# LSTM kernel: two per-step semaphores dropped, input scaling and input transposes spread over other steps, startup reordered

A Trainium2 kernel in raw Bass, reviewed for correctness before it was run.

## The reference

~~~python
import numpy as np
import jax
import jax.numpy as jnp
def _softmax(x, axis=-1):
    return jax.nn.softmax(x, axis=axis)
def _gelu(x):
    return jax.nn.gelu(x, approximate=True)
def _silu(x):
    return jax.nn.silu(x)
def _sigmoid(x):
    return jax.nn.sigmoid(x)
def _layernorm(x, axis=-1, eps=1e-05):
    m = jnp.mean(x, axis=axis, keepdims=True)
    v = jnp.var(x, axis=axis, keepdims=True)
    return (x - m) / jnp.sqrt(v + eps)
def _scatter_add(tgt, idx, src, axis=0):
    return tgt.at[idx].add(src)
def _segment_sum(src, seg, n):
    return jax.ops.segment_sum(src, seg, n)
kernel_name = 'mk_cond_resid_d1_seqx_r2_e607f8'
def setup_inputs(seed: int=0):
    np.random.seed(seed)
    _w = jnp.asarray
    def _rec_inputs():
        import jax
        import jax.numpy as jnp
        _rk = jax.random.key(seed)
        x = -0.000125 + 0.9999 * jax.random.normal(jax.random.fold_in(_rk, 1), (32, 128, 512), jnp.float32)
        _lenS = 128 - jax.random.randint(jax.random.fold_in(_rk, 7), (32,), 0, max(1, 128 // 4) + 1, jnp.int32)
        _lenS2 = 128 - jax.random.randint(jax.random.fold_in(_rk, 8), (32,), 0, max(1, 128 // 4) + 1, jnp.int32)
        cond_1024 = -0.00493535 + 1.00056 * jax.random.normal(jax.random.fold_in(_rk, 11), (32, 512), jnp.float32)
        return (x, cond_1024)
    x, cond_1024 = _rec_inputs()
    def _L0_cond_setup():
        import jax, jax.numpy as jnp
        import numpy as np
        import math
        N, T, D, H = (64, 256, 512, 512)
        key = jax.random.key(seed)
        k1, k2, k3, k4 = jax.random.split(key, 4)
        x = jax.random.normal(k1, (N, T, D), dtype=jnp.float32)
        h0 = jax.random.normal(k2, (N, H), dtype=jnp.float32)
        Wx = jax.random.normal(k3, (D, 4 * H), dtype=jnp.float32) / math.sqrt(D)
        Wh = jax.random.normal(k4, (H, 4 * H), dtype=jnp.float32) / math.sqrt(H)
        b = jnp.zeros((4 * H,), dtype=jnp.float32)
        return {'x': x, 'h0': h0, 'Wx': Wx, 'Wh': Wh, 'b': b}
    _L0_cond_all = _L0_cond_setup()
    _L0_cond_in = {k: v for k, v in _L0_cond_all.items() if k in ('Wx', 'Wh', 'b')}
    del _L0_cond_all
    return {'x': x, 'cond_1024': cond_1024, 'L0_cond_Wx': _L0_cond_in['Wx'], 'L0_cond_Wh': _L0_cond_in['Wh'], 'L0_cond_b': _L0_cond_in['b']}
def reference(x, cond_1024, L0_cond_Wx, L0_cond_Wh, L0_cond_b):
    import jax
    import jax.numpy as jnp
    def _L0_cond_ref(x, h0, Wx, Wh, b):
        import jax, jax.numpy as jnp
        import numpy as np
        import math
        N, T, D, H = (64, 256, 512, 512)
        Hdim = h0.shape[1]
        xW = jnp.einsum('ntd,dg->ntg', x, Wx) + b
        def step(carry, xw_t):
            prev_h, prev_c = carry
            a = xw_t + prev_h @ Wh
            i = jax.nn.sigmoid(a[:, :Hdim])
            f = jax.nn.sigmoid(a[:, Hdim:2 * Hdim])
            o = jax.nn.sigmoid(a[:, 2 * Hdim:3 * Hdim])
            g = jnp.tanh(a[:, 3 * Hdim:])
            next_c = f * prev_c + i * g
            next_h = o * jnp.tanh(next_c)
            return ((next_h, next_c), next_h)
        c0 = jnp.zeros_like(h0)
        _, hs = jax.lax.scan(step, (h0, c0), jnp.swapaxes(xW, 0, 1))
        return jnp.swapaxes(hs, 0, 1)
    x = x + _L0_cond_ref(x, cond_1024, L0_cond_Wx, L0_cond_Wh, L0_cond_b)
    return x
_drawn_inputs = setup_inputs
def setup_inputs(seed=0):
    import zlib
    import numpy as np
    out = dict(_drawn_inputs(seed))
    spreads = {'L0_cond_b': (0.0, 0.1)}
    factors = {'cond_1024': 3.314}
    for name, (base, spread) in spreads.items():
        noise = np.random.default_rng([zlib.crc32(name.encode()), seed]).standard_normal(out[name].shape)
        drawn = base * np.exp(spread * noise) if base else spread * noise
        out[name] = jnp.asarray(drawn.astype(out[name].dtype))
    for name, factor in factors.items():
        out[name] = (out[name] * factor).astype(out[name].dtype)
    return out
~~~

## The kernel before

This version passed the check below.

~~~python
import concourse.bass as bass
from concourse import mybir
from contextlib import ExitStack
F32 = mybir.dt.float32
F16 = mybir.dt.float16
I32 = mybir.dt.int32
ALU = mybir.AluOpType
ACT = mybir.ActivationFunctionType
AX = mybir.AxisListType.X
P = 128
Q = 32
TB = 4
RING = 8
BANKS = 4
AHEAD_PRODUCT = 6
AHEAD_TURN = 2
AHEAD_SPLIT = 3
AHEAD_LOAD = 4
HEAD = 14
H_SCALE = float(2 ** HEAD)
TINY = 2.0 ** -60
ONE_EXP = 1 << 23
HI, LO = 0, 1
OUT_FREE = 16
H_FREE = 2
PRODUCTS = ((HI, HI), (HI, LO), (LO, HI))
def lstm_kernel(nc: bass.Bass, x: bass.AP, h0: bass.AP, wx: bass.AP, wh: bass.AP, bias: bass.AP,
                out: bass.AP):
    B, T, D = x.shape
    H = h0.shape[1]
    G = wx.shape[1] // H
    K = D // P
    J = H // P
    M = P // Q
    GC = G * P
    NBLK = T // TB
    LOOPS = (NBLK - AHEAD_LOAD) // 2
    assert B == Q and D == H and J * B == P and TB * B == P and G == 4 and GC == 512
    x_rows = x.rearrange("b (q t) d -> q t b d", t=TB)
    x_units = x.rearrange("b (q t) (j c) -> q j b t c", t=TB, j=J)
    out_units = out.rearrange("b (q t) (j c) -> q j b t c", t=TB, j=J)
    wx_rows = wx.rearrange("(k p) n -> k p n", p=P)
    wh_rows = wh.rearrange("(j m x) n -> m j x n", m=M, x=Q)
    ctx = ExitStack()
    with ctx:
        def sb(name, shape, dt):
            return ctx.enter_context(nc.sbuf_tensor(name, shape, dt))
        def pb(name, shape, dt):
            return ctx.enter_context(nc.psum_tensor(name, shape, dt))
        def sem(name):
            return ctx.enter_context(nc.semaphore(name))
        wx_raw = sb("wx_raw", [P, K, G * H], F32)
        wh_raw = sb("wh_raw", [P, M, G * H], F32)
        wx_part = sb("wx_part", [P, 2, K, J, GC], F16)
        wh_part = sb("wh_part", [P, 2, M, J, GC], F16)
        bias_row = sb("bias_row", [1, G * H], F32)
        bias_all = sb("bias_all", [P, G * H], F32)
        w_max = sb("w_max", [P, 2, K], F32)
        w_max1 = sb("w_max1", [P, 2], F32)
        w_top = sb("w_top", [P, 2], F32)
        w_exp = sb("w_exp", [P, 2], I32)
        w_scale = sb("w_scale", [P, 2], I32)
        w_unscale = sb("w_unscale", [P, 2], I32)
        seed_scale = sb("seed_scale", [P, 1], F32)
        gate_unscale = sb("gate_unscale", [P, 1], I32)
        ident = sb("ident", [P, P], F16)
        zeros = sb("zeros", [P, GC], F16)
        x_in = sb("x_in", [P, 2, D], F32)
        x_max = sb("x_max", [P, 1], F32)
        x_exp = sb("x_exp", [P, 1], I32)
        x_scale = sb("x_scale", [P, 1], I32)
        x_unscale = sb("x_unscale", [P, 2], I32)
        xw_scale = sb("xw_scale", [P, 1], F32)
        x_part = sb("x_part", [P, 2, 2, D], F16)
        xT = sb("xT", [P, 2, 2, K, P], F16)
        xw = sb("xw", [P, J, GC], F32)
        seeds = sb("seeds", [P, 2, TB, GC], F32)
        h0_in = sb("h0_in", [B, H], F32)
        h0_max = sb("h0_max", [B, 1], F32)
        h0_exp = sb("h0_exp", [B, 1], I32)
        h0_scale = sb("h0_scale", [B, 1], I32)
        h0_unscale = sb("h0_unscale", [B, 1], I32)
        h0_rel = sb("h0_rel", [B, 1], F32)
        h0_part = sb("h0_part", [B, 2, H], F16)
        h0_units = sb("h0_units", [P, 2, P], F16)
        h0_rel_all = sb("h0_rel_all", [P, 1], F32)
        h0_prod = sb("h0_prod", [P, GC], F32)
        seed0 = sb("seed0", [P, GC], F32)
        if_act = sb("if_act", [P, 2, 2, P], F32)
        g_act = sb("g_act", [P, 2, P], F32)
        o_act = sb("o_act", [P, 2, P], F32)
        fc = sb("fc", [P, P], F32)
        ig = sb("ig", [P, P], F32)
        c = sb("c", [P, 2, P], F32)
        tc = sb("tc", [P, 2, P], F32)
        h = sb("h", [P, 2, P], F32)
        h_part = sb("h_part", [P, 2, P], F16)
        hT = sb("hT", [P, 2, 2, M, B], F16)
        x_res = sb("x_res", [P, 2, TB, P], F32)
        out_buf = sb("out_buf", [P, 2, TB, P], F32)
        gates = [pb(f"gates{n}", [P, GC], F32) for n in range(BANKS)]
        xp = [pb(f"xp{n}", [P, GC], F32) for n in range(2)]
        trp = pb("trp", [P, 2, K, P], F16)
        wx_in = [sem(f"wx_in{k}") for k in range(K)]
        wh_in = [sem(f"wh_in{k}") for k in range(M)]
        bias_in = sem("bias_in")
        bias_ready = sem("bias_ready")
        h0_loaded = sem("h0_loaded")
        h0_moved = sem("h0_moved")
        x_in_loaded = [sem(f"x_in_loaded{n}") for n in range(2)]
        x_res_loaded = [sem(f"x_res_loaded{n}") for n in range(2)]
        seeds_moved = [sem(f"seeds_moved{n}") for n in range(2)]
        out_stored = [sem(f"out_stored{n}") for n in range(2)]
        const_ready = sem("const_ready")
        w_max_ready = sem("w_max_ready")
        w_top_ready = sem("w_top_ready")
        w_scale_ready = sem("w_scale_ready")
        w_hi_ready = sem("w_hi_ready")
        wx_ready = sem("wx_ready")
        wh_ready = sem("wh_ready")
        small = sem("small")
        banks_open = sem("banks_open")
        h0_parts_ready = sem("h0_parts_ready")
        h0_product = sem("h0_product")
        x_max_ready = sem("x_max_ready")
        xw_scale_ready = sem("xw_scale_ready")
        x_hi_ready = sem("x_hi_ready")
        x_part_ready = sem("x_part_ready")
        x_turned = sem("x_turned")
        xT_ready = sem("xT_ready")
        xp_done = sem("xp_done")
        xw_ready = sem("xw_ready")
        seeded = sem("seeded")
        gates_done = sem("gates_done")
        if_ready = sem("if_ready")
        g_ready = sem("g_ready")
        o_ready = sem("o_ready")
        fc_ready = sem("fc_ready")
        ig_ready = sem("ig_ready")
        c_ready = sem("c_ready")
        tc_ready = sem("tc_ready")
        h_hi_ready = sem("h_hi_ready")
        hT_hi_ready = sem("hT_hi_ready")
        h_ready = sem("h_ready")
        h_lo_ready = sem("h_lo_ready")
        hT_lo_ready = sem("hT_lo_ready")
        out_ready = sem("out_ready")
        f32v = lambda t: t.bitcast(F32)
        has = lambda i, n: not isinstance(i, int) or 0 <= 2 * i + n < NBLK
        block_of = lambda i, n: 2 * i + n
        uses = lambda i, n: i + n // 2 + 1
        block = ctx.enter_context(nc.Block())
        @block.sync
        def _(sp):
            def load_x(i, n):
                if has(i, n):
                    if has(i, n - 2):
                        sp.wait_ge(x_part_ready, block_of(i, n - 2) + 1)
                    for t in range(TB):
                        sp.dma_start(x_in[Q * t:Q * t + Q, n % 2, :],
                                     x_rows[block_of(i, n), t, :, :]).then_inc(x_in_loaded[n % 2], 16)
            def load_residual(i, n):
                if has(i, n):
                    for j in range(J):
                        sp.dma_start(x_res[Q * j:Q * j + Q, n % 2, :, :],
                                     x_units[block_of(i, n), j, :, :, :]).then_inc(x_res_loaded[n % 2], 16)
            def move_seeds(i, n, j):
                if has(i, n):
                    sp.wait_ge(xw_ready, TB * block_of(i, n) + j + 1)
                    for t in range(TB):
                        sp.dma_start(seeds[Q * j:Q * j + Q, n % 2, t, :],
                                     xw[Q * t:Q * t + Q, j, :]).then_inc(seeds_moved[n % 2], 16)
            def block_dmas(i, n):
                load_x(i, n + AHEAD_LOAD)
                for r in range(TB):
                    ahead, j = divmod(TB * n + r + AHEAD_PRODUCT, J)
                    if j == 0 and has(i, ahead):
                        sp.wait_ge(seeded, TB * block_of(i, ahead - 2) + TB - 1)
                    move_seeds(i, ahead, j)
                sp.wait_ge(out_ready, H_FREE + TB * block_of(i, n) + TB)
                for j in range(J):
                    sp.dma_start(out_units[block_of(i, n), j, :, :, :],
                                 out_buf[Q * j:Q * j + Q, n % 2, :, :]).then_inc(out_stored[n % 2], 16)
                load_residual(i, n + 2)
            for n in range(2):
                sp.sem_inc(out_stored[n], OUT_FREE)
            load_x(0, 0)
            sp.dma_start(h0_in[:, :], h0).then_inc(h0_loaded, 16)
            sp.dma_start(bias_row[:, :], bias.rearrange("(a n) -> a n", a=1)).then_inc(bias_in, 16)
            for k in range(K):
                sp.dma_start(wx_raw[:, k, :], wx_rows[k, :, :]).then_inc(wx_in[k], 16)
            load_x(0, 1)
            for m in range(M):
                for j in range(J):
                    sp.dma_start(wh_raw[Q * j:Q * j + Q, m, :], wh_rows[m, j, :, :]).then_inc(wh_in[m], 16)
            sp.wait_ge(h0_parts_ready, 1)
            for j in range(J):
                sp.dma_start(h0_units[Q * j:Q * j + Q, :, :],
                             h0_part[:, :, P * j:P * j + P]).then_inc(h0_moved, 16)
                sp.dma_start(h0_rel_all[Q * j:Q * j + Q, :], h0_rel[:, :]).then_inc(h0_moved, 16)
            load_x(0, 2)
            load_residual(0, 0)
            load_residual(0, 1)
            load_x(0, 3)
            for n in range(AHEAD_PRODUCT):
                move_seeds(0, *divmod(n, J))
            with sp.Fori(0, LOOPS) as i:
                for n in range(2):
                    block_dmas(i, n)
            for n in range(NBLK - 2 * LOOPS):
                block_dmas(LOOPS, n)
            for n in range(2):
                sp.wait_ge(out_stored[n], OUT_FREE + 16 * J * (NBLK // 2))
        @block.gpsimd
        def _(pool):
            pool.memset(zeros[:, :], 0.0).then_inc(const_ready, 1)
            pool.memset(ident[:, :], 0.0).then_inc(const_ready, 1)
            pool.wait_ge(const_ready, 2)
            pool.affine_select(out=ident[:, :], in_=ident[:, :], compare_op=ALU.not_equal, fill=1.0,
                               base=0, pattern=[[-1, P]], channel_multiplier=1).then_inc(const_ready, 1)
            pool.wait_ge(bias_in, 16)
            pool.partition_broadcast(bias_all[:, :], bias_row[:, :]).then_inc(bias_ready, 1)
            for w in range(2):
                pool.wait_ge(w_max_ready, w + 1)
                pool.partition_all_reduce(w_top[:, w:w + 1], w_max1[:, w:w + 1], P,
                                          bass.bass_isa.ReduceOp.max).then_inc(w_top_ready, 1)
            pool.sem_inc(out_ready, H_FREE)
            def residual(i, s):
                n, r = s // TB, s % TB
                if r == 0:
                    pool.wait_ge(x_res_loaded[n % 2], 16 * J * uses(i, n))
                    pool.wait_ge(out_stored[n % 2], OUT_FREE + 16 * J * (uses(i, n) - 1))
                pool.wait_ge(h_ready, RING * i + s + 1)
                pool.tensor_tensor(out=out_buf[:, n % 2, r, :], in0=h[:, s % 2, :],
                                   in1=x_res[:, n % 2, r, :], op=ALU.add).then_inc(out_ready, 1)
            with pool.Fori(0, LOOPS) as i:
                for s in range(RING):
                    residual(i, s)
            for s in range(T - RING * LOOPS):
                residual(LOOPS, s)
        @block.scalar
        def _(act):
            def weight_hi(raw, part, w, count):
                act.wait_ge(w_scale_ready, w + 1)
                for j in range(J):
                    for k in range(count):
                        by_gate = raw[:, k, :].rearrange("p (g j c) -> p j g c", g=G, j=J)
                        act.activation(part[:, HI, k, j, :].rearrange("p (g c) -> p g c", g=G),
                                       by_gate[:, j, :, :], ACT.Copy,
                                       scale=f32v(w_scale[:, w:w + 1])).then_inc(w_hi_ready, 1)
            def take_turned(i, n):
                if has(i, n):
                    act.wait_ge(x_turned, block_of(i, n) + 1)
                    if has(i, n - 2):
                        act.wait_ge(xp_done, TB * (block_of(i, n) - 1))
                    act.activation(xT[:, n % 2, :, :, :].rearrange("p a k c -> p (a k c)"),
                                   trp[:, :, :, :].rearrange("p a k c -> p (a k c)"),
                                   ACT.Copy).then_inc(xT_ready, 1)
            def seed(i, s):
                n, r = s // TB, s % TB
                if r == 0 or (isinstance(i, int) and i == 0 and s == 1):
                    act.wait_ge(seeds_moved[n % 2], 16 * TB * J * uses(i, n))
                act.activation(gates[s % BANKS][:, :], seeds[:, n % 2, r, :], ACT.Copy,
                               scale=seed_scale[:, :]).then_inc(seeded, 1)
            def step(i, s):
                u = s % 2
                bank = gates[s % BANKS]
                unscale = f32v(gate_unscale[:, :])
                act.wait_ge(gates_done, RING * i + s + 1)
                act.activation(if_act[:, u, :, :].rearrange("p a c -> p (a c)"), bank[:, 0:2 * P],
                               ACT.Sigmoid, scale=unscale).then_inc(if_ready, 1)
                act.activation(g_act[:, u, :], bank[:, 3 * P:4 * P], ACT.Tanh,
                               scale=unscale).then_inc(g_ready, 1)
                act.activation(o_act[:, u, :], bank[:, 2 * P:3 * P], ACT.Sigmoid,
                               scale=unscale).then_inc(o_ready, 1)
                act.wait_ge(c_ready, RING * i + s + 1)
                act.activation(tc[:, u, :], c[:, u, :], ACT.Tanh).then_inc(tc_ready, 1)
                if not isinstance(i, int) or RING * i + s + 2 < T:
                    seed(i, s + 2)
                if s % TB == 1:
                    take_turned(i, s // TB + AHEAD_TURN)
            take_turned(0, 0)
            weight_hi(wx_raw, wx_part, 0, K)
            take_turned(0, 1)
            weight_hi(wh_raw, wh_part, 1, M)
            act.wait_ge(banks_open, 1)
            seed(0, 1)
            with act.Fori(0, LOOPS) as i:
                for s in range(RING):
                    step(i, s)
            for s in range(T - RING * LOOPS):
                step(LOOPS, s)
        @block.vector
        def _(dve):
            done = [0]
            def link(instruction):
                instruction.then_inc(small, 1)
                done[0] += 1
                dve.wait_ge(small, done[0])
            def scales(top, exp, scale, unscale):
                link(nc.vector.tensor_scalar(top, top, TINY, None, ALU.max))
                link(nc.vector.tensor_scalar(exp, top.bitcast(I32), 0x7F800000, None, ALU.bitwise_and))
                link(nc.vector.tensor_scalar(scale, exp, -1.0, float((HEAD + 2 * 127) * ONE_EXP),
                                             ALU.mult, ALU.add))
                link(nc.vector.tensor_scalar(unscale, exp, float(-HEAD * ONE_EXP), None, ALU.add))
            def weight_max(raw, arrived, w, k, transfers):
                dve.wait_ge(arrived[k], 16 * transfers)
                link(nc.vector.tensor_reduce(w_max[:, w, k:k + 1], raw[:, k, :], AX, ALU.max,
                                             apply_absolute_value=True))
            def weight_max_ready(w):
                nc.vector.tensor_reduce(w_max1[:, w:w + 1], w_max[:, w, :], AX, ALU.max)\
                  .then_inc(w_max_ready, 1)
            def weight_scales(w):
                dve.wait_ge(w_top_ready, w + 1)
                scales(w_top[:, w:w + 1], w_exp[:, w:w + 1], w_scale[:, w:w + 1],
                       w_unscale[:, w:w + 1])
                if w == 1:
                    link(nc.vector.tensor_scalar(seed_scale[:, :], f32v(w_scale[:, 1:2]), H_SCALE,
                                                 None, ALU.mult))
                    link(nc.vector.tensor_scalar(gate_unscale[:, :], w_exp[:, 1:2],
                                                 float(-2 * HEAD * ONE_EXP), None, ALU.add))
                dve.sem_inc(w_scale_ready, 1)
            def weight_lo(raw, part, w, j, count, ready):
                for k in range(count):
                    dve.wait_ge(w_hi_ready, (w * J + j) * K + k + 1)
                    by_gate = raw[:, k, :].rearrange("p (g j c) -> p j g c", g=G, j=J)
                    last = nc.vector.scalar_tensor_tensor(
                        out=part[:, LO, k, j, :].rearrange("p (g c) -> p g c", g=G),
                        in0=by_gate[:, j, :, :], scalar=f32v(w_scale[:, w:w + 1]),
                        in1=part[:, HI, k, j, :].rearrange("p (g c) -> p g c", g=G),
                        op0=ALU.mult, op1=ALU.subtract)
                last.then_inc(ready, 1)
            x_ops = [0]
            def x_scales(i, n):
                if not has(i, n):
                    return
                dve.wait_ge(x_in_loaded[n % 2], 16 * TB * uses(i, n))
                base = 5 * block_of(i, n)
                def x_link(instruction):
                    instruction.then_inc(x_max_ready, 1)
                    x_ops[0] += 1
                    dve.wait_ge(x_max_ready, base + x_ops[0])
                x_ops[0] = 0
                x_link(nc.vector.tensor_reduce(x_max[:, :], x_in[:, n % 2, :], AX, ALU.max,
                                               apply_absolute_value=True))
                x_link(nc.vector.tensor_scalar(x_max[:, :], x_max[:, :], TINY, None, ALU.max))
                x_link(nc.vector.tensor_scalar(x_exp[:, :], x_max[:, :].bitcast(I32), 0x7F800000, None,
                                               ALU.bitwise_and))
                x_link(nc.vector.tensor_scalar(x_scale[:, :], x_exp[:, :], -1.0,
                                               float((HEAD + 2 * 127) * ONE_EXP), ALU.mult, ALU.add))
                x_link(nc.vector.tensor_scalar(x_unscale[:, n % 2:n % 2 + 1], x_exp[:, :], float(-HEAD * ONE_EXP),
                                               None, ALU.add))
            def x_hi(i, n):
                if has(i, n):
                    nc.vector.tensor_scalar(x_part[:, n % 2, HI, :], x_in[:, n % 2, :],
                                            f32v(x_scale[:, :]), None, ALU.mult).then_inc(x_hi_ready, 1)
            def x_lo(i, n):
                if has(i, n):
                    dve.wait_ge(x_hi_ready, block_of(i, n) + 1)
                    nc.vector.scalar_tensor_tensor(
                        out=x_part[:, n % 2, LO, :], in0=x_in[:, n % 2, :], scalar=f32v(x_scale[:, :]),
                        in1=x_part[:, n % 2, HI, :], op0=ALU.mult,
                        op1=ALU.subtract).then_inc(x_part_ready, 1)
            def take_product(i, n, j):
                if not has(i, n):
                    return
                if j == 0:
                    nc.vector.tensor_scalar(xw_scale[:, :], f32v(x_unscale[:, n % 2:n % 2 + 1]),
                                            f32v(w_unscale[:, 0:1]), None, ALU.mult)\
                      .then_inc(xw_scale_ready, 1)
                    dve.wait_ge(xw_scale_ready, block_of(i, n) + 1)
                dve.wait_ge(xp_done, TB * block_of(i, n) + j + 1)
                if j == 0 and has(i, n - 1):
                    dve.wait_ge(seeds_moved[(n - 1) % 2], 16 * TB * J * uses(i, n - 1))
                nc.vector.scalar_tensor_tensor(
                    out=xw[:, j, :].rearrange("p (g c) -> p g c", g=G),
                    in0=xp[j % 2][:, :].rearrange("p (g c) -> p g c", g=G),
                    scalar=xw_scale[:, :],
                    in1=bias_all[:, :].rearrange("p (g j c) -> p j g c", g=G, j=J)[:, j, :, :],
                    op0=ALU.mult, op1=ALU.add).then_inc(xw_ready, 1)
            def step(i, s):
                u = s % 2
                now = RING * i + s + 1
                dve.wait_ge(if_ready, now)
                nc.vector.tensor_tensor(out=fc[:, :], in0=if_act[:, u, 1, :], in1=c[:, 1 - u, :],
                                        op=ALU.mult).then_inc(fc_ready, 1)
                dve.wait_ge(g_ready, now)
                nc.vector.tensor_tensor(out=ig[:, :], in0=if_act[:, u, 0, :], in1=g_act[:, u, :],
                                        op=ALU.mult).then_inc(ig_ready, 1)
                dve.wait_ge(fc_ready, now)
                dve.wait_ge(ig_ready, now)
                nc.vector.tensor_tensor(out=c[:, u, :], in0=fc[:, :], in1=ig[:, :],
                                        op=ALU.add).then_inc(c_ready, 1)
                dve.wait_ge(o_ready, now)
                dve.wait_ge(tc_ready, now)
                last = isinstance(i, int) and RING * i + s == T - 1
                if not last:
                    nc.vector.scalar_tensor_tensor(out=h_part[:, HI, :], in0=tc[:, u, :],
                                                   scalar=H_SCALE, in1=o_act[:, u, :], op0=ALU.mult,
                                                   op1=ALU.mult).then_inc(h_hi_ready, 1)
                    dve.wait_ge(h_hi_ready, now)
                    nc.vector.transpose(hT[:, 1 - u, HI, :, :].rearrange("p m b -> p (m b)"),
                                        h_part[:, HI, :]).then_inc(hT_hi_ready, 1)
                dve.wait_ge(out_ready, now)
                nc.vector.tensor_tensor(out=h[:, u, :], in0=tc[:, u, :], in1=o_act[:, u, :],
                                        op=ALU.mult).then_inc(h_ready, 1)
                if not last:
                    dve.wait_ge(h_ready, now)
                    nc.vector.scalar_tensor_tensor(out=h_part[:, LO, :], in0=h[:, u, :],
                                                   scalar=H_SCALE, in1=h_part[:, HI, :], op0=ALU.mult,
                                                   op1=ALU.subtract).then_inc(h_lo_ready, 1)
                    dve.wait_ge(h_lo_ready, now)
                    nc.vector.transpose(hT[:, 1 - u, LO, :, :].rearrange("p m b -> p (m b)"),
                                        h_part[:, LO, :]).then_inc(hT_lo_ready, 1)
                n, r = s // TB, s % TB
                take_product(i, *divmod(s + AHEAD_PRODUCT, J))
                if r == 0:
                    x_scales(i, n + AHEAD_SPLIT)
                if r == 1:
                    x_hi(i, n + AHEAD_SPLIT)
                if r == 2:
                    x_lo(i, n + AHEAD_SPLIT)
            def x_split(n):
                x_hi(0, n)
                x_lo(0, n)
            nc.vector.memset(c[:, 1, :], 0.0)
            dve.wait_ge(h0_loaded, 16)
            link(nc.vector.tensor_reduce(h0_max[:, :], h0_in[:, :], AX, ALU.max,
                                         apply_absolute_value=True))
            scales(h0_max[:, :], h0_exp[:, :], h0_scale[:, :], h0_unscale[:, :])
            link(nc.vector.tensor_scalar(h0_rel[:, :], f32v(h0_unscale[:, :]), H_SCALE, None, ALU.mult))
            link(nc.vector.tensor_scalar(h0_part[:, HI, :], h0_in[:, :], f32v(h0_scale[:, :]), None,
                                         ALU.mult))
            nc.vector.scalar_tensor_tensor(
                out=h0_part[:, LO, :], in0=h0_in[:, :], scalar=f32v(h0_scale[:, :]),
                in1=h0_part[:, HI, :], op0=ALU.mult, op1=ALU.subtract).then_inc(h0_parts_ready, 1)
            x_scales(0, 0)
            x_split(0)
            for k in range(K):
                weight_max(wx_raw, wx_in, 0, k, 1)
            weight_max_ready(0)
            weight_scales(0)
            dve.wait_ge(bias_ready, 1)
            for j in range(J):
                weight_lo(wx_raw, wx_part, 0, j, K, wx_ready)
                if j > 0:
                    take_product(0, 0, j - 1)
            x_scales(0, 1)
            x_split(1)
            for m in range(M):
                weight_max(wh_raw, wh_in, 1, m, J)
                if m == 0:
                    take_product(0, 0, J - 1)
            weight_max_ready(1)
            x_scales(0, 2)
            weight_scales(1)
            for j in range(J):
                weight_lo(wh_raw, wh_part, 1, j, M, wh_ready)
                if J + j < AHEAD_PRODUCT:
                    take_product(0, 1, j)
            x_split(2)
            dve.wait_ge(h0_moved, 16 * 2 * J)
            nc.vector.transpose(hT[:, 0, HI, :, :].rearrange("p m b -> p (m b)"),
                                h0_units[:, HI, :]).then_inc(hT_hi_ready, 1)
            nc.vector.transpose(hT[:, 0, LO, :, :].rearrange("p m b -> p (m b)"),
                                h0_units[:, LO, :]).then_inc(hT_lo_ready, 1)
            dve.wait_ge(seeds_moved[0], 16 * TB * J)
            link(nc.vector.tensor_scalar(seed0[:, :], seeds[:, 0, 0, :], seed_scale[:, :], None,
                                         ALU.mult))
            dve.wait_ge(h0_product, 1)
            link(nc.vector.tensor_scalar(h0_prod[:, :], gates[0][:, :], h0_rel_all[:, :], None,
                                         ALU.mult))
            nc.vector.tensor_tensor(out=gates[0][:, :], in0=h0_prod[:, :], in1=seed0[:, :],
                                    op=ALU.add).then_inc(gates_done, 1)
            with dve.Fori(0, LOOPS) as i:
                for s in range(RING):
                    step(i, s)
            for s in range(T - RING * LOOPS):
                step(LOOPS, s)
        @block.tensor
        def _(pe):
            def recurrent(bank, half, start, before_lo):
                for a, w in PRODUCTS:
                    if a == LO:
                        before_lo()
                    for m in range(M):
                        for j in range(J):
                            last = nc.tensor.matmul(
                                bank[Q * j:Q * j + Q, :], hT[:, half, a, m, :],
                                wh_part[:, w, m, j, :], start=start and (a, w, m) == (HI, HI, 0),
                                stop=(a, w, m) == (LO, HI, M - 1), skip_group_check=True)
                return last
            def product(i, n, j):
                if not has(i, n):
                    return
                if j == 0:
                    pe.wait_ge(xT_ready, block_of(i, n) + 1)
                if not isinstance(i, int) or i > 0 or TB * n + j >= 2:
                    pe.wait_ge(xw_ready, TB * block_of(i, n) + j - 1)
                for a, w in PRODUCTS:
                    for k in range(K):
                        last = nc.tensor.matmul(
                            xp[j % 2][:, :], xT[:, n % 2, a, k, :], wx_part[:, w, k, j, :],
                            start=(a, w, k) == (HI, HI, 0), stop=(a, w, k) == (LO, HI, K - 1))
                last.then_inc(xp_done, 1)
            def turn(i, n, a):
                if not has(i, n):
                    return
                pe.wait_ge((x_hi_ready, x_part_ready)[a], block_of(i, n) + 1)
                if a == HI and has(i, n - 1):
                    pe.wait_ge(xT_ready, block_of(i, n))
                for k in range(K):
                    last = nc.tensor.transpose(trp[:, a, k, :], x_part[:, n % 2, a, P * k:P * k + P],
                                               ident[:, :])
                if a == LO:
                    last.then_inc(x_turned, 1)
            def step(i, s):
                product(i, *divmod(s + AHEAD_PRODUCT, J))
                if s % TB < 2:
                    turn(i, s // TB + AHEAD_TURN, (HI, LO)[s % TB])
                if isinstance(i, int) and RING * i + s == T - 1:
                    return
                nxt = RING * i + s + 1
                pe.wait_ge(seeded, nxt)
                pe.wait_ge(hT_hi_ready, nxt + 1)
                recurrent(gates[(s + 1) % BANKS], (s + 1) % 2, False,
                          lambda: pe.wait_ge(hT_lo_ready, nxt + 1)).then_inc(gates_done, 1)
            pe.wait_ge(const_ready, 3)
            for n in range(1, BANKS):
                last = nc.tensor.matmul(gates[n][:, :], ident[:, :], zeros[:, :], start=True, stop=True)
            last.then_inc(banks_open, 1)
            turn(0, 0, HI)
            turn(0, 0, LO)
            for j in range(J):
                pe.wait_ge(wx_ready, j + 1)
                product(0, 0, j)
            turn(0, 1, HI)
            turn(0, 1, LO)
            for n in range(J, AHEAD_PRODUCT):
                product(0, *divmod(n, J))
            pe.wait_ge(wh_ready, J)
            pe.wait_ge(hT_hi_ready, 1)
            recurrent(gates[0], 0, True, lambda: pe.wait_ge(hT_lo_ready, 1)).then_inc(h0_product, 1)
            with pe.Fori(0, LOOPS) as i:
                for s in range(RING):
                    step(i, s)
            for s in range(T - RING * LOOPS):
                step(LOOPS, s)
_INS = ['x', 'cond_1024', 'L0_cond_Wx', 'L0_cond_Wh', 'L0_cond_b']
_OUTS = [((32, 128, 512), 'float32')]
def kernel(**inputs):
    import numpy as _np
    import concourse.bacc as _bacc
    from concourse import mybir as _mybir
    from concourse.bass_utils import run_bass_kernel_spmd as _run
    nc = _bacc.Bacc("TRN2", target_bir_lowering=False, num_devices=1)
    arrays, args = {}, []
    for name in _INS:
        a = _np.ascontiguousarray(inputs[name])
        arrays[f"in_{name}_dram"] = a
        args.append(nc.dram_tensor(f"in_{name}_dram", a.shape, _mybir.dt.from_np(a.dtype), kind="ExternalInput").ap())
    for i, (shape, dtype) in enumerate(_OUTS):
        dt = _mybir.dt.from_np(_np.dtype(dtype))
        args.append(nc.dram_tensor(f"out_{i}_dram", shape, dt, kind="ExternalOutput").ap())
    lstm_kernel(nc, *args)
    r = _run(nc, [arrays], core_ids=[0])
    got = tuple(r.results[0][f"out_{i}_dram"] for i in range(len(_OUTS)))
    return got[0]
~~~

## The change

The change shortens the per-step critical path and evens out the side work around it. It drops the semaphores for `o_act` and `fc`, because a later operation of the same engine already signals. It computes a block's input scale one step ahead of the split, and it turns the fp16 halves in four pieces of two transposes, one per step. Startup measures the recurrent weights' maximum earlier so that their split can overlap the first input products, and the PE's wait for the seed moves to the head of its step.

~~~diff
--- before.py
+++ after.py
@@ -133,10 +133,8 @@
         seeded = sem("seeded")
         gates_done = sem("gates_done")
         if_ready = sem("if_ready")
         g_ready = sem("g_ready")
-        o_ready = sem("o_ready")
-        fc_ready = sem("fc_ready")
         ig_ready = sem("ig_ready")
         c_ready = sem("c_ready")
         tc_ready = sem("tc_ready")
         h_hi_ready = sem("h_hi_ready")
@@ -271,9 +269,9 @@
                                ACT.Sigmoid, scale=unscale).then_inc(if_ready, 1)
                 act.activation(g_act[:, u, :], bank[:, 3 * P:4 * P], ACT.Tanh,
                                scale=unscale).then_inc(g_ready, 1)
                 act.activation(o_act[:, u, :], bank[:, 2 * P:3 * P], ACT.Sigmoid,
-                               scale=unscale).then_inc(o_ready, 1)
+                               scale=unscale)
                 act.wait_ge(c_ready, RING * i + s + 1)
                 act.activation(tc[:, u, :], c[:, u, :], ACT.Tanh).then_inc(tc_ready, 1)
                 if not isinstance(i, int) or RING * i + s + 2 < T:
                     seed(i, s + 2)
@@ -382,17 +380,15 @@
                 u = s % 2
                 now = RING * i + s + 1
                 dve.wait_ge(if_ready, now)
                 nc.vector.tensor_tensor(out=fc[:, :], in0=if_act[:, u, 1, :], in1=c[:, 1 - u, :],
-                                        op=ALU.mult).then_inc(fc_ready, 1)
+                                        op=ALU.mult)
                 dve.wait_ge(g_ready, now)
                 nc.vector.tensor_tensor(out=ig[:, :], in0=if_act[:, u, 0, :], in1=g_act[:, u, :],
                                         op=ALU.mult).then_inc(ig_ready, 1)
-                dve.wait_ge(fc_ready, now)
                 dve.wait_ge(ig_ready, now)
                 nc.vector.tensor_tensor(out=c[:, u, :], in0=fc[:, :], in1=ig[:, :],
                                         op=ALU.add).then_inc(c_ready, 1)
-                dve.wait_ge(o_ready, now)
                 dve.wait_ge(tc_ready, now)
                 last = isinstance(i, int) and RING * i + s == T - 1
                 if not last:
                     nc.vector.scalar_tensor_tensor(out=h_part[:, HI, :], in0=tc[:, u, :],
@@ -414,13 +410,13 @@
                                         h_part[:, LO, :]).then_inc(hT_lo_ready, 1)
                 n, r = s // TB, s % TB
                 take_product(i, *divmod(s + AHEAD_PRODUCT, J))
                 if r == 0:
-                    x_scales(i, n + AHEAD_SPLIT)
+                    x_hi(i, n + AHEAD_SPLIT)
                 if r == 1:
-                    x_hi(i, n + AHEAD_SPLIT)
-                if r == 2:
                     x_lo(i, n + AHEAD_SPLIT)
+                if r == 3:
+                    x_scales(i, n + AHEAD_SPLIT + 1)
             def x_split(n):
                 x_hi(0, n)
                 x_lo(0, n)
             nc.vector.memset(c[:, 1, :], 0.0)
@@ -442,24 +438,25 @@
             weight_scales(0)
             dve.wait_ge(bias_ready, 1)
             for j in range(J):
                 weight_lo(wx_raw, wx_part, 0, j, K, wx_ready)
-                if j > 0:
-                    take_product(0, 0, j - 1)
+            for m in range(M):
+                weight_max(wh_raw, wh_in, 1, m, J)
+            weight_max_ready(1)
+            take_product(0, 0, 0)
+            take_product(0, 0, 1)
+            weight_scales(1)
             x_scales(0, 1)
             x_split(1)
-            for m in range(M):
-                weight_max(wh_raw, wh_in, 1, m, J)
-                if m == 0:
-                    take_product(0, 0, J - 1)
-            weight_max_ready(1)
-            x_scales(0, 2)
-            weight_scales(1)
             for j in range(J):
                 weight_lo(wh_raw, wh_part, 1, j, M, wh_ready)
-                if J + j < AHEAD_PRODUCT:
-                    take_product(0, 1, j)
+                if j < 2:
+                    take_product(0, 0, 2 + j)
+            for j in range(AHEAD_PRODUCT - J):
+                take_product(0, 1, j)
+            x_scales(0, 2)
             x_split(2)
+            x_scales(0, 3)
             dve.wait_ge(h0_moved, 16 * 2 * J)
             nc.vector.transpose(hT[:, 0, HI, :, :].rearrange("p m b -> p (m b)"),
                                 h0_units[:, HI, :]).then_inc(hT_hi_ready, 1)
             nc.vector.transpose(hT[:, 0, LO, :, :].rearrange("p m b -> p (m b)"),
@@ -502,43 +499,52 @@
                         last = nc.tensor.matmul(
                             xp[j % 2][:, :], xT[:, n % 2, a, k, :], wx_part[:, w, k, j, :],
                             start=(a, w, k) == (HI, HI, 0), stop=(a, w, k) == (LO, HI, K - 1))
                 last.then_inc(xp_done, 1)
-            def turn(i, n, a):
+            def turn(i, n, a, half):
                 if not has(i, n):
                     return
-                pe.wait_ge((x_hi_ready, x_part_ready)[a], block_of(i, n) + 1)
-                if a == HI and has(i, n - 1):
-                    pe.wait_ge(xT_ready, block_of(i, n))
-                for k in range(K):
+                if half == 0:
+                    pe.wait_ge((x_hi_ready, x_part_ready)[a], block_of(i, n) + 1)
+                    if a == HI and has(i, n - 1):
+                        pe.wait_ge(xT_ready, block_of(i, n))
+                for k in range(half * K // 2, (half + 1) * K // 2):
                     last = nc.tensor.transpose(trp[:, a, k, :], x_part[:, n % 2, a, P * k:P * k + P],
                                                ident[:, :])
-                if a == LO:
+                if (a, half) == (LO, 1):
                     last.then_inc(x_turned, 1)
             def step(i, s):
+                if not isinstance(i, int) or RING * i + s < T - 1:
+                    pe.wait_ge(seeded, RING * i + s + 1)
                 product(i, *divmod(s + AHEAD_PRODUCT, J))
-                if s % TB < 2:
-                    turn(i, s // TB + AHEAD_TURN, (HI, LO)[s % TB])
+                n, r = s // TB, s % TB
+                if r < 2:
+                    turn(i, n + AHEAD_TURN, LO, r)
+                else:
+                    turn(i, n + AHEAD_TURN + 1, HI, r - 2)
                 if isinstance(i, int) and RING * i + s == T - 1:
                     return
                 nxt = RING * i + s + 1
-                pe.wait_ge(seeded, nxt)
                 pe.wait_ge(hT_hi_ready, nxt + 1)
                 recurrent(gates[(s + 1) % BANKS], (s + 1) % 2, False,
                           lambda: pe.wait_ge(hT_lo_ready, nxt + 1)).then_inc(gates_done, 1)
             pe.wait_ge(const_ready, 3)
             for n in range(1, BANKS):
                 last = nc.tensor.matmul(gates[n][:, :], ident[:, :], zeros[:, :], start=True, stop=True)
             last.then_inc(banks_open, 1)
-            turn(0, 0, HI)
-            turn(0, 0, LO)
+            for a in (HI, LO):
+                for half in range(2):
+                    turn(0, 0, a, half)
             for j in range(J):
                 pe.wait_ge(wx_ready, j + 1)
                 product(0, 0, j)
-            turn(0, 1, HI)
-            turn(0, 1, LO)
+            for a in (HI, LO):
+                for half in range(2):
+                    turn(0, 1, a, half)
             for n in range(J, AHEAD_PRODUCT):
                 product(0, *divmod(n, J))
+            for half in range(2):
+                turn(0, 2, HI, half)
             pe.wait_ge(wh_ready, J)
             pe.wait_ge(hT_hi_ready, 1)
             recurrent(gates[0], 0, True, lambda: pe.wait_ge(hT_lo_ready, 1)).then_inc(h0_product, 1)
             with pe.Fori(0, LOOPS) as i:
~~~

## The check

The check is the build for the chip, then a run in the instruction-level simulator with its race detector on. The run must end, and the outputs must be finite and agree with the reference within bounds. The ways it can end:

A. it passes
B. a data race: two accesses to the same memory (SBUF, PSUM or DRAM) that nothing orders, a PSUM bank conflict among them
C. a semaphore race: a wait that different increments can meet, or an increment or clear that is not ordered with a wait and can change what the wait sees
D. deadlock or hang: instructions wait on each other for ever, whether the build finds the cycle, the simulator stops, or the run times out
E. NaN or inf turns up in an output or on the way
F. wrong values: finite, but they differ from the reference by more than the check allows
G. a read of memory that was never written or still holds another tile's data, or an access out of bounds
H. the build refuses the kernel: no space, an operand or instruction that the hardware rules do not allow, or a check of the builder such as low-precision accumulation
I. the chip stops the program with an error

## The review, before the run

Notation: T=128, NBLK=32, LOOPS=14, and step s=4n+r lies in block n. The tail has 16 steps.

**Dropped semaphores.**
- `o_act` is written by ACT just before the `tc` activation, which increments `tc_ready`. DVE reads `o_act` only after `dve.wait_ge(tc_ready, now)`, so it relies on ACT completing in order.
- `fc` precedes `ig` on DVE, and `dve.wait_ge(ig_ready, now)` stands before `c` is formed.
- The accepted version already leaned on this rule. `weight_lo` increments only on its last of four instructions and PE reads all four. `memset(c[:, 1, :])` carries no increment and is covered by later waits.
- The Trainium skill's TensorE page calls ACT and DVE strict FIFO. The VectorE page asks for a semaphore on a same-engine read-after-write, and the `ig_ready` wait supplies one.
- Reuse of `o_act[u]` two steps later is held by `gates_done`, which follows `hT_lo_ready` and the reads of `o_act`.

**Scale buffers.** This place deserves the least trust.
- `x_scales(m)` now runs at step 4(m-4)+3. It overwrites the single `x_scale` and slot m%2 of `x_unscale`.
- The last reader of the old `x_scale` is `x_lo(m-1)` at step 4(m-4)+1, which is earlier.
- The old `x_unscale` slot belongs to block m-2. `take_product(m-2, 0)` reads it at step 4(m-4)+2, one step earlier, and waits on `xw_scale_ready`. Products j=1..3 use only `xw_scale`.
- At startup, `x_scales(0, 2)` follows `take_product(0, 0, 0)`. `x_scales(0, 3)` follows both `take_product(0, 1, 0)` and `x_split(2)`. Step 0 then runs `x_hi(3)` with block 3's scale.
- `x_max_ready` uses base 5·block and the blocks still come in order. The last in-loop call is block 26+1+4=31, and the tail's block 32 is cut by `has`.

**Input load.** `x_scales(n+4)` at step 4n+3 needs `load_x(n+4)`. SP issues it first in block n, after outputs through step 4n-1 and `x_part_ready` ≥ n+3. The latter is `x_lo(n+2)`, at step 4n-3. Neither depends on step 4n+3, so there is no cycle.

**Transposes and `trp` (one 2 KiB bank).**
- Block m's HI halves are written at PE steps 4(m-3)+2 and +3, and its LO halves at 4(m-2) and +1.
- The HI half 0 waits `xT_ready` ≥ m, so ACT has copied block m-1 out before PE writes the bank again. Half 1 and LO follow in PE order.
- `x_turned` rises once per block, on (LO, 1). ACT takes block n+2 at step 4n+1, after that increment.
- PE step 4n+2 waits `x_hi_ready` ≥ n+4, met at DVE step 4n.
- `x_hi(m)` and `x_lo(m)` overwrite `x_part` slot m%2 at steps 4(m-3) and 4(m-3)+1. PE's last reads there were at 4(m-5)+3 for HI and 4(m-4)+1 for LO. They are ordered through `gates_done` and `if_ready`.
- Startup turns blocks 0 and 1 and the HI part of block 2; the loop begins with block 2's LO. The tail ends with block 31.

**Early `seeded` wait.** PE step s waits for s+1, which ACT gives at step s-1. At a block edge s+1=4n, that seed needs `product(n, 3)`, issued at PE step 4n-3=s-2. No later product is needed. The guard `RING * i + s < T - 1` matches 127 seeds.

**Startup deadlock.**
- PE products 2 and 3 need `xw_ready` 1 and 2. DVE gives both before `weight_scales(1)`.
- `x_split(1)` follows and lets PE turn block 1. ACT then passes `take_turned(0, 1)` and splits `wh`, so `weight_lo` for `wh` can run.
- Products (0,2) and (0,3) are taken before `take_product(0, 1, 0)` waits on `seeds_moved[0]`=256.
- SP's `load_x(0, 3)` needs `x_part_ready` 2, already given, so it reaches the seed moves.

**Other checks.**
- The DMA semaphores are waited at full counts, and a slot's next load is gated by `x_part_ready`.
- `half * K // 2` gives 0..2 and 2..4.
- No reference to `o_ready` or `fc_ready` remains.
- The arithmetic, shapes and dtypes are unchanged.

Chances: A 91%, B 4%, C 1%, D 2%, E 0.5%, F 1%, G 0.2%, H 0.2%, I 0.1%.
Forecast: A.

## The result

The version failed with a data race.

~~~text
RaceCondition: Single-core race (core 0)
WRITE(xw_scale) without proper synchronization with prior op READ(xw_scale) which is DVE instruction #72, but this WRITE is only synchronized with DVE instructions through #62.
Prior Instruction I-974 : DVE TensorScalarPtr wait:S[xp_done]>=4 out=[dt.float32@xw_set+1536:[[2048, 128], [1, 512]]] in=[dt.float32@xp1_set:[[512, 128], [1, 512]], dt.float32@xw_scale_set:[[1, 128], [1, 1]], dt.float32@bias_all_set+384:[[2048, 128], [512, 4], [1, 128]]] op0=AluOpType.mult reverse0=False op1=AluOpType.add reverse1=False apply_transpose=False is_tensor_scalar_addr=False is_scalar_tensor_tensor=True is_tensor_tensor_scan=False negate_second_output=False  update:S[xw_ready]++1
Current Instruction I-991 : DVE TensorScalarPtr out=[dt.float32@xw_scale_set:[[1, 128], [1, 1]]] in=[dt.float32@x_unscale_set+1:[[2, 128], [1, 1]], dt.float32@w_unscale_set:[[2, 128], [1, 1]]] op0=AluOpType.mult reverse0=False op1=AluOpType.bypass reverse1=False apply_transpose=False is_tensor_scalar_addr=False is_scalar_tensor_tensor=False is_tensor_tensor_scan=False negate_second_output=False  update:S[xw_scale_ready]++1
~~~

## The repair

A later version passed the same check. Against the failing version:

~~~diff
--- before.py
+++ after.py
@@ -70,7 +70,7 @@
         x_exp = sb("x_exp", [P, 1], I32)
         x_scale = sb("x_scale", [P, 1], I32)
         x_unscale = sb("x_unscale", [P, 2], I32)
-        xw_scale = sb("xw_scale", [P, 1], F32)
+        xw_scale = sb("xw_scale", [P, 2], F32)
         x_part = sb("x_part", [P, 2, 2, D], F16)
         xT = sb("xT", [P, 2, 2, K, P], F16)
         xw = sb("xw", [P, J, GC], F32)
@@ -363,7 +363,7 @@
                 if not has(i, n):
                     return
                 if j == 0:
-                    nc.vector.tensor_scalar(xw_scale[:, :], f32v(x_unscale[:, n % 2:n % 2 + 1]),
+                    nc.vector.tensor_scalar(xw_scale[:, n % 2:n % 2 + 1], f32v(x_unscale[:, n % 2:n % 2 + 1]),
                                             f32v(w_unscale[:, 0:1]), None, ALU.mult)\
                       .then_inc(xw_scale_ready, 1)
                     dve.wait_ge(xw_scale_ready, block_of(i, n) + 1)
@@ -373,7 +373,7 @@
                 nc.vector.scalar_tensor_tensor(
                     out=xw[:, j, :].rearrange("p (g c) -> p g c", g=G),
                     in0=xp[j % 2][:, :].rearrange("p (g c) -> p g c", g=G),
-                    scalar=xw_scale[:, :],
+                    scalar=xw_scale[:, n % 2:n % 2 + 1],
                     in1=bias_all[:, :].rearrange("p (g j c) -> p j g c", g=G, j=J)[:, j, :, :],
                     op0=ALU.mult, op1=ALU.add).then_inc(xw_ready, 1)
             def step(i, s):
~~~

## Which parts matter

Each of these was run through the same check:

- only the part of the repair at lines 73 to 73 (from `xw_scale = sb("xw_scale", [P, 1], F32)`) of the failing version: was refused by the build ("AssertionError: tensor_scalar free size mismatch: AP[0] has 2 elements per partition, AP[1] has 1 elements per partition /   line 571, in kernel: lstm_kernel(nc, *args) /   line 291, in lstm_kernel: @block.vector")
- only the part of the repair at lines 366 to 366 (from `nc.vector.tensor_scalar(xw_scale[:, :], f32v(x_unscale[:, n % 2:n % 2 `) of the failing version: was refused by the build ("IndexError: slice (Some(1), Some(2), None) for dimension 1 is out of range [0, 1] for [128, 1] /   line 571, in kernel: lstm_kernel(nc, *args) /   line 291, in lstm_kernel: @block.vector")
- only the part of the repair at lines 376 to 376 (from `scalar=xw_scale[:, :],`) of the failing version: was refused by the build ("IndexError: slice (Some(1), Some(2), None) for dimension 1 is out of range [0, 1] for [128, 1] /   line 571, in kernel: lstm_kernel(nc, *args) /   line 291, in lstm_kernel: @block.vector")
- the repair without its part at lines 73 to 73 (from `xw_scale = sb("xw_scale", [P, 1], F32)`) of the failing version: was refused by the build ("IndexError: slice (Some(1), Some(2), None) for dimension 1 is out of range [0, 1] for [128, 1] /   line 571, in kernel: lstm_kernel(nc, *args) /   line 291, in lstm_kernel: @block.vector")
- the repair without its part at lines 366 to 366 (from `nc.vector.tensor_scalar(xw_scale[:, :], f32v(x_unscale[:, n % 2:n % 2 `) of the failing version: was refused by the build ("AssertionError: tensor_scalar free size mismatch: AP[0] has 2 elements per partition, AP[1] has 1 elements per partition /   line 571, in kernel: lstm_kernel(nc, *args) /   line 291, in lstm_kernel: @block.vector")
- the repair without its part at lines 376 to 376 (from `scalar=xw_scale[:, :],`) of the failing version: was refused by the build ("AssertionError: scalar_tensor_tensor scalar must be a scalar (free_size=1), got 2 /   line 571, in kernel: lstm_kernel(nc, *args) /   line 291, in lstm_kernel: @block.vector")

## Why

**The fault.** `xw_scale` is one column, `sb("xw_scale", [P, 1], F32)`. `take_product(i, n, 0)` writes it and all four products of block n read it. The write for block n+1 must therefore wait until product 3 of block n has read it. In the new startup no wait ahead of block 1's write shows this.

The new DVE order is: `weight_scales(1)`, `x_scales(0, 1)`, `x_split(1)`, then `weight_lo` for `wh` with `take_product(0, 0, 2 + j)` after j=0 and j=1. After that come `weight_lo` for j=2 and j=3, and then `take_product(0, 1, 0)`.

**Counting it out.** Count the DVE datapath instructions with the `memset` of `c` as 1.
- Through `x_split(0)`: 16. Through the `wx` split: 41. Through `weight_max_ready(1)`: 46.
- Products 0 and 1 of block 0 are 47 to 49, `weight_scales(1)` is 50 to 55, and `x_scales(0, 1)` is 56 to 60.
- `x_hi(0, 1)` is 61 and `x_lo(0, 1)` is 62.
- `weight_lo` j=0 is 63 to 66, product 2 is 67, `weight_lo` j=1 is 68 to 71, and product 3 is 72.
- `weight_lo` j=2 and j=3 are 73 to 80. The new `xw_scale` write is 81.

The tool's prior instruction is #72. It writes `xw_set+1536`, reads `xp1_set` and waits for `S[xp_done]>=4`, which is product 3 of block 0. The current one reads `x_unscale_set+1`, which is block 1.

**Why the limit is #62.** After 62, DVE learns of its own progress only through other engines. `weight_lo` waits on `w_hi_ready`. ACT's `weight_hi` for `wh` follows `take_turned(0, 1)`, which waits on `x_turned`. PE raises that after waiting for `x_part_ready`, which 62 incremented. The `xp_done` waits for products 2 and 3 reach back only to `xw_ready` 1 and 2. No `link` or `x_link` stands between 72 and 81.

Inside `take_product` the write also comes too early. The wait on `seeds_moved` would prove `xw_ready` 4, because SP waits for it before moving those seeds, but that wait stands below the write.

**Why the old version passed.** Product 3 of block 0 ran after `weight_max` m=0. The linked `weight_max` calls, `x_scales(0, 2)` and `weight_scales(1)` followed before `take_product(0, 1, 0)`. Each waits on a later DVE instruction, which put product 3 in the known past. The reordering removed these incidental fences. Inside the loop, two successive products are separated by the step's `dve.wait_ge(ig_ready, now)`, so the gap is a startup one.

**The repair.** It gives `xw_scale` two columns, and the write and the scalar operand both use `n % 2`. Block 1's write now touches bytes that block 0's products never read. Column 0 is written again for block 2, inside the loop and after many waits. This removes the conflict itself rather than hiding it.

The three changed lines form one unit. Each alone and each pair was refused by the build over shapes or slices, so all three are needed. Those runs say nothing more about the race.

The dropped `o_ready` and `fc_ready`, the half transposes, the earlier `seeded` wait and the in-loop shift of `x_scales` all remain in the version that passes, as the new startup order does. None of the former adds or removes a wait between 72 and 81, so they did not cause this failure.

Moving the `xw_scale` write below the `seeds_moved` wait should also order it (not run). So should a self-wait on `xw_ready` before the write (not run).

## On a chip

Probably only the checker objects. The Trainium skill's page "VectorE: DVE Perf Modes" says the next op does not start until the pipe empties, though it adds that an op that is not held starts earlier, and its measured hazard is a read after a write, which one intervening DVE op removes; here eight ops stand between the read and the later write. That page does not measure a write after a read, and no chip run is shown.

## The review in hindsight

The review cleared `x_unscale` rightly and left out the buffer beside it. It wrote "Products j=1..3 use only `xw_scale`" to clear `x_unscale`, and then never listed `xw_scale` with its own writer, readers and ordering. That sentence names the three late readers of a single-column buffer, which the next block's `take_product` overwrites.

It came close again under startup: "Products (0,2) and (0,3) are taken before `take_product(0, 1, 0)` waits on `seeds_moved[0]`=256". That was a check for deadlock. It did not notice that the `xw_scale` write stands above that wait in `take_product`, so the wait cannot protect it.

Elsewhere it gave "which is earlier" as the ordering between two DVE instructions. That conclusion held, because `ig_ready` waits of later steps lie between the two, but the review named program order alone.

Listing the semaphore waits between `take_product(0, 0, 3)` and `take_product(0, 1, 0)` would have shown only `w_hi_ready`, and following it through ACT and PE ends at `x_lo(0, 1)`. The dropped semaphores, the transposes and the absence of deadlock were judged in agreement with the repaired version, which keeps all of them and passes.

## What to carry to other kernels

When straight-line startup code is reordered, find every buffer that is written again and list the waits now standing between its last read and the next write, on the same engine too. A self-wait meant for something else may have been the only fence, and moving it away exposes the pair to the race detector. Check also that a wait stands above the write it should protect. A second slot for a small per-block scalar removes the overlap between neighbouring blocks, but the reuse of a slot two blocks later still has to be checked for an ordering wait.
